# A change to a kernel

A Trainium2 kernel in Tile for eight cores. Each change is traced through the code before it is run; then its result is given, and at the end why.

## The inputs

From the reference program:

~~~python
kernel_name = 'mk_prb_d1_jaxref_r2_24aaca'
_drawn_inputs = setup_float32
def setup_float32(seed: int=0):
    np.random.seed(seed)
    _w = jnp.asarray
    def _L0_attn_setup():
        import jax, jax.numpy as jnp
        import numpy as np
        EMB = 512
        HEADS = 16
        HEAD_DIM = EMB // HEADS
        key = jax.random.key(0)
        ks = jax.random.split(key, 5)
        B, N = (2, 1024)
        x = jax.random.normal(ks[0], (B, N, EMB), dtype=jnp.float32)
        lim_qkv = 1.0 / np.sqrt(EMB)
        qkv_w = jax.random.uniform(ks[1], (3 * EMB, EMB), minval=-lim_qkv, maxval=lim_qkv, dtype=jnp.float32)
        qkv_b = jax.random.uniform(ks[2], (3 * EMB,), minval=-lim_qkv, maxval=lim_qkv, dtype=jnp.float32)
        proj_w = jax.random.uniform(ks[3], (EMB, EMB), minval=-lim_qkv, maxval=lim_qkv, dtype=jnp.float32)
        proj_b = jax.random.uniform(ks[4], (EMB,), minval=-lim_qkv, maxval=lim_qkv, dtype=jnp.float32)
        return {'x': x, 'qkv_w': qkv_w, 'qkv_b': qkv_b, 'proj_w': proj_w, 'proj_b': proj_b}
    _L0_attn_in = _L0_attn_setup()
    def _L0_ffn_setup():
        import jax, jax.numpy as jnp
        import numpy as np
        TOP_K = 2
        key = jax.random.key(0)
        ks = jax.random.split(key, 6)
        B, S, D, E = (8, 2048, 512, 8)
        s = 1.0 / np.sqrt(D)
        return {'x': jax.random.normal(ks[0], (B, S, D), dtype=jnp.float32), 'Wr': jax.random.normal(ks[1], (D, E), dtype=jnp.float32) * s, 'br': jnp.zeros((E,), dtype=jnp.float32), 'W1': jax.random.normal(ks[2], (E, D, D), dtype=jnp.float32) * s, 'b1': jnp.zeros((E, D), dtype=jnp.float32), 'W2': jax.random.normal(ks[3], (E, D, D), dtype=jnp.float32) * s, 'b2': jnp.zeros((E, D), dtype=jnp.float32)}
    _L0_ffn_in = _L0_ffn_setup()
    _d = {'L0_attn_x': _L0_attn_in['x'], 'L0_attn_qkv_w': _L0_attn_in['qkv_w'], 'L0_attn_qkv_b': _L0_attn_in['qkv_b'], 'L0_attn_proj_w': _L0_attn_in['proj_w'], 'L0_attn_proj_b': _L0_attn_in['proj_b'], 'L0_ffn_Wr': _L0_ffn_in['Wr'], 'L0_ffn_br': _L0_ffn_in['br'], 'L0_ffn_W1': _L0_ffn_in['W1'], 'L0_ffn_b1': _L0_ffn_in['b1'], 'L0_ffn_W2': _L0_ffn_in['W2'], 'L0_ffn_b2': _L0_ffn_in['b2']}
    _x0 = _d['L0_attn_x']
    _d['L0_attn_x'] = jax.random.normal(jax.random.fold_in(jax.random.key(0), 1), (4, 2048, 512), dtype=_x0.dtype)
    del _x0
    return _d
def setup_float32(seed=0):
    import zlib
    import numpy as np
    out = dict(_drawn_inputs(seed))
    spreads = {'L0_ffn_br': (0.0, 0.1), 'L0_ffn_b1': (0.0, 0.1), 'L0_ffn_b2': (0.0, 0.1)}
    factors = {'L0_attn_qkv_w': 3.531, 'L0_attn_qkv_b': 4.175, 'L0_attn_proj_b': 3.037}
    for name, (base, spread) in spreads.items():
        noise = np.random.default_rng([zlib.crc32(name.encode()), seed]).standard_normal(out[name].shape)
        drawn = base * np.exp(spread * noise) if base else spread * noise
        out[name] = jnp.asarray(drawn.astype(out[name].dtype))
    for name, factor in factors.items():
        out[name] = (out[name] * factor).astype(out[name].dtype)
    return out
def setup_inputs():
    return {k: jnp.asarray(v).astype(jnp.bfloat16) for k, v in setup_float32(0).items()}
~~~

## The kernel

This version passes the check below.

~~~python
import concourse.bass as bass
import concourse.tile as tile
from contextlib import ExitStack
from concourse import masks, mybir
F32 = mybir.dt.float32
BF16 = mybir.dt.bfloat16
I32 = mybir.dt.int32
U32 = mybir.dt.uint32
AF = mybir.ActivationFunctionType
ALU = mybir.AluOpType
AX = mybir.AxisListType
ACT = mybir.EngineType.Activation
PE = mybir.EngineType.PE
DVE = mybir.EngineType.DVE
PSUM = bass.MemoryType.PSUM
D = 512
OWN = 1024
QC = 256
EPS = 1e-5
SCALE = 32 ** -0.5
GAMMA = 70.0
REC_MAX = 1e30
def input_shard_spec():
    return {"L0_attn_x": (("core_a", "core_b"), None, None)}
def kernel(tc: tile.TileContext, ins: dict, outs: list) -> None:
    nc = tc.nc
    ins = {k: v[tuple(slice(None) for _ in v.shape)] for k, v in ins.items()}
    x = ins["L0_attn_x"]
    qkv_w, qkv_b = ins["L0_attn_qkv_w"], ins["L0_attn_qkv_b"]
    proj_w, proj_b = ins["L0_attn_proj_w"], ins["L0_attn_proj_b"]
    Wr, br = ins["L0_ffn_Wr"], ins["L0_ffn_br"]
    W1, b1 = ins["L0_ffn_W1"], ins["L0_ffn_b1"]
    W2, b2 = ins["L0_ffn_W2"], ins["L0_ffn_b2"]
    out = outs[0][:, :, :].flatten_outer_dims()
    pid = nc.sync.partition_id()
    half = pid % 2
    base_own = nc.sync.snap(half * OWN)
    base_oth = nc.sync.snap(OWN - half * OWN)
    partner = nc.s_assert_within(nc.sync.snap(pid + 1 - half * 2), 0, 7)
    with ExitStack() as st:
        st.enter_context(tc.manual_schedule(engines={PE, ACT, DVE}))
        const = st.enter_context(tc.tile_pool(name="const", bufs=1))
        work = st.enter_context(tc.tile_pool(name="work", bufs=2))
        lnp = st.enter_context(tc.tile_pool(name="lnp", bufs=3))
        pp = st.enter_context(tc.tile_pool(name="pp", bufs=4))
        pap = st.enter_context(tc.tile_pool(name="pap", bufs=4))
        shp = st.enter_context(tc.tile_pool(name="shp", bufs=1))
        qp = st.enter_context(tc.tile_pool(name="qp", bufs=6))
        xt = [const.tile([128, 2, D], BF16, name=f"x{i}") for i in range(4)]
        xt += [shp.tile([128, 2, D], BF16, name=f"x{i}", offset=16 * 1024 + (i - 4) * 2048) for i in range(4, 8)]
        def load_x(eng, i, bases):
            src = x[0, bass.ds(bases[i // 4] + (i % 4) * 256, 256), :]
            eng.dma_start(out=xt[i][:], in_=src.rearrange("(t p) d -> p t d", p=128))
        qw_v = qkv_w.rearrange("(b p) d -> p b d", p=128)
        wraw = shp.tile([128, 12, D], BF16, name="wraw", offset=0)
        praw = shp.tile([128, 4, D], BF16, name="praw", offset=12 * 1024)
        bases = [base_own, base_oth]
        nc.scalar.dma_start(out=wraw[:, 4, :], in_=qw_v[:, 4, :])
        for i in range(8):
            load_x(nc.sync, i, bases)
        epst = const.tile([128, 1], F32, name="epst")
        nc.gpsimd.memset(epst[:], EPS)
        warm = const.tile([128, 1], F32, name="warm")
        nc.scalar.activation(warm[:], epst[:], AF.Sqrt)
        ident = const.tile([128, 128], BF16, name="ident")
        masks.make_identity(nc, ident[:])
        qb = const.tile([128, 12], BF16, name="qb")
        nc.scalar.dma_start(out=qb[:], in_=qkv_b.rearrange("(b p) -> p b", p=128))
        nc.scalar.dma_start(out=wraw[:, 0, :], in_=qw_v[:, 0, :])
        for b in (8, 9):
            nc.scalar.dma_start(out=wraw[:, b, :], in_=qw_v[:, b, :])
        x0r = const.tile([1, D], BF16, name="x0r")
        nc.sync.dma_start(out=x0r[:], in_=x[0, 0:1, :])
        x0c = const.tile([128, 4], BF16, name="x0c")
        nc.sync.dma_start(out=x0c[:], in_=x[0, 0, :].rearrange("(k p) -> p k", p=128))
        wr = const.tile([128, 4, 8], BF16, name="wr")
        nc.sync.dma_start(out=wr[:], in_=Wr.rearrange("(k p) e -> p k e", p=128))
        brr = const.tile([1, 8], BF16, name="brr")
        nc.sync.dma_start(out=brr[:], in_=br.unsqueeze(0))
        for g in range(1, 4):
            for part in range(3):
                if part < 2 or g > 1:
                    nc.sync.dma_start(out=wraw[:, part * 4 + g, :], in_=qw_v[:, part * 4 + g, :])
        nc.sync.dma_start(out=praw[:], in_=proj_w.rearrange("(b p) d -> p b d", p=128))
        onesb = const.tile([128, 128], BF16, name="onesb")
        nc.gpsimd.memset(onesb[:], 1.0)
        halves = const.tile([128, 32], BF16, name="halves")
        nc.gpsimd.memset(halves[:], 0.5)
        selr = const.tile([128, 128], BF16, name="selr")
        nc.gpsimd.memset(selr[:], 0.0)
        blk = const.tile([128, 128], BF16, name="blk")
        nc.gpsimd.memset(blk[:], 0.0)
        for j in range(4):
            nc.gpsimd.memset(selr[32 * j:32 * j + 1, :], 1.0)
            nc.gpsimd.memset(blk[32 * j:32 * j + 32, 32 * j:32 * j + 32], 1.0)
        sel3 = const.tile([4, 128], BF16, name="sel3")
        nc.gpsimd.memset(sel3[:], 1.0)
        nc.gpsimd.memset(sel3[0:2, :], 2.0)
        qbf = const.tile([128, 8], F32, name="qbf")
        xnT = [const.tile([128, 4, 256], BF16, name=f"xnT{i}") for i in range(8)]
        xn, mvs, sds = {}, {}, {}
        st6s, rss, nms = {}, {}, {}
        def ln_stats(i):
            st6 = st6s[i] = lnp.tile([128, 2, 6], F32, name="st6")
            mvs[i] = lnp.tile([128, 2, 2], F32, name="mv")
            sds[i] = lnp.tile([128, 2], F32, name="sd")
        def ln_bn(i, t):
            nc.vector.bn_stats(st6s[i][:, t, :], xt[i][:, t, :])
        def ln_aggr(i):
            for t in range(2):
                nc.vector.bn_aggr(mvs[i][:, t, :], st6s[i][:, t, :])
        def ln_sqrt(i):
            nc.scalar.activation(sds[i][:], mvs[i][:, :, 1], AF.Sqrt, bias=epst[:])
        def ln_rs(i):
            rss[i] = lnp.tile([128, 2], F32, name="rs")
            nms[i] = lnp.tile([128, 2], F32, name="nm")
            nc.vector.reciprocal(rss[i][:], sds[i][:])
        def ln_apply(i):
            rs, nm = rss[i], nms[i]
            nc.vector.scalar_tensor_tensor(nm[:], mvs[i][:, :, 0], -1.0, rs[:], op0=ALU.mult, op1=ALU.mult)
            xn[i] = lnp.tile([128, 2, D], BF16, name="xn")
            nc.gpsimd.tensor_scalar(xn[i][:, 0, :], xt[i][:, 0, :], rs[:, 0:1], nm[:, 0:1], op0=ALU.mult, op1=ALU.add)
            nc.gpsimd.tensor_scalar(xn[i][:, 1, :], xt[i][:, 1, :], rs[:, 1:2], nm[:, 1:2], op0=ALU.mult, op1=ALU.add)
        def transpose_pair(ps, i):
            for t in range(2):
                for k in range(4):
                    nc.tensor.transpose(ps[:, k, t * 128:t * 128 + 128], xn[i][:, t, k * 128:k * 128 + 128], ident[:])
            yield
            nc.scalar.copy(xnT[i][:], ps)
        wT = const.tile([128, 12, 4, 128], BF16, name="wT")
        pT = const.tile([128, 4, D], BF16, name="pT")
        def w_transpose(ps, blks, cp):
            ps = ps.rearrange("p (j k c) -> p j k c", j=2, k=4)
            for j, b in enumerate(blks):
                for k in range(4):
                    nc.tensor.transpose(ps[:, j, k, :], wraw[:, b, k * 128:k * 128 + 128], ident[:])
            yield
            for j, b in enumerate(blks):
                cp(wT[:, b], ps[:, j])
        def p_transpose(ps, k0):
            ps = ps.rearrange("p (k c) -> p k c", k=2)
            for k in range(2):
                for b in range(4):
                    nc.tensor.transpose(ps[:, k, b * 128:b * 128 + 128], praw[:, b, (k0 + k) * 128:(k0 + k) * 128 + 128], ident[:])
            yield
            nc.vector.tensor_copy(pT[:, k0:k0 + 2, :], ps)
        QT, CR, sqq = {}, {}, {}
        KW = 1026
        KT = [const.tile([128, 2, KW], BF16, name=f"KT{g}") for g in range(4)]
        V = [const.tile([128, 2, 4, 2, 256], BF16, name=f"V{g}") for g in range(2)]
        kmx = [const.tile([128, 8], F32, name=f"kmx{g}") for g in range(4)]
        k2 = [const.tile([128, 1], F32, name=f"k2_{g}") for g in range(4)]
        sqk = {}
        def q_proj(ps, c, g):
            for k in range(4):
                nc.tensor.matmul(ps, wT[:, g, k, :], xnT[c][:, k, :], start=k == 0, stop=k == 3)
            yield
            QT[c, g] = qp.tile([128, QC], BF16, name="QT")
            nc.vector.tensor_scalar(QT[c, g][:], ps, qbf[:, g:g + 1], None, op0=ALU.add)
            sqq[c, g] = work.tile([128, QC], BF16, name="sqq", bufs=3)
            nc.vector.tensor_tensor(sqq[c, g][:], QT[c, g][:], QT[c, g][:], op=ALU.mult)
        def q_shift(ps, c, g):
            nc.tensor.matmul(ps, blk[:], sqq[c, g][:], start=True, stop=True)
            yield
            b = work.tile([128, QC], F32, name="qn")
            nc.vector.tensor_scalar(b[:], ps, k2[g][:], None, op0=ALU.mult)
            nc.vector.tensor_scalar(b[:].bitcast(I32), b[:].bitcast(I32), 1, None, op0=ALU.logical_shift_right)
            nc.vector.tensor_scalar(b[:].bitcast(I32), b[:].bitcast(I32), float(0x1FC00100), None, op0=ALU.add)
            CR[c, g] = qp.tile([128, QC], BF16, name="CR")
            nc.vector.tensor_scalar(CR[c, g][:], b[:], -1.01 / SCALE, GAMMA / SCALE, op0=ALU.mult, op1=ALU.add)
        def k_proj(ps, g, i, on_act=False):
            for k in range(4):
                nc.tensor.matmul(ps, wT[:, 4 + g, k, :], xnT[i][:, k, :], start=k == 0, stop=k == 3)
            yield
            dst = KT[g][:, i // 4, (i % 4) * 256:(i % 4) * 256 + 256]
            if on_act:
                nc.scalar.activation(dst, ps, AF.Identity, bias=qbf[:, 4 + g:5 + g])
            else:
                nc.vector.tensor_scalar(dst, ps, qbf[:, 4 + g:5 + g], None, op0=ALU.add)
            if not on_act:
                k_sq(g, i, nc.vector)
        def k_sq(g, i, eng):
            dst = KT[g][:, i // 4, (i % 4) * 256:(i % 4) * 256 + 256]
            sqk[g, i] = work.tile([128, 256], BF16, name="sqk", bufs=4)
            eng.tensor_tensor(sqk[g, i][:], dst, dst, op=ALU.mult)
        def k_norm(ps, g, i):
            nc.tensor.matmul(ps, blk[:], sqk[g, i][:], start=True, stop=True)
            yield
            nc.vector.tensor_reduce(kmx[g][:, i:i + 1], ps, op=ALU.max, axis=AX.X)
            if g == 0 and i == 7:
                nc.vector.tensor_reduce(k2[g][:], kmx[g][:], op=ALU.max, axis=AX.X)
                nc.vector.tensor_scalar(k2[g][:], k2[g][:], SCALE * SCALE, None, op0=ALU.mult)
            if g > 0 and i == 3:
                nc.vector.tensor_reduce(kf(g, 0), kmx[g][:, 0:4], op=ALU.max, axis=AX.X)
        def kf(g, h):
            return KT[g][:, h, 1024:1026].bitcast(F32)
        def gather(src, name, n):
            buf = shp.tile([128, 8, n], BF16, name=name, offset=16 * 1024)
            with tc.collective(replica_groups=[list(range(8))], shared_outs=[buf[:]], sems=1) as cc:
                (recv,) = cc.sems
                inc = cc.remote_dma_broadcast_einops(buf[:], src, remote_sem=recv, repeat="R p f -> S p R f")
                cc.wait_inc(recv, inc, acquire=[buf[:]])
            return buf[:, bass.ds(partner, 1), :].rearrange("p o f -> p (o f)")
        def k_share(g):
            nc.sync.dma_start(out=KT[g][:, 1, :], in_=gather(KT[g][:, 0, :], f"kb{g}", KW))
        def v_share(r):
            f = lambda h: V[1][:, h, 2 * r:2 * r + 2].rearrange("p a b c -> p (a b c)")
            nc.sync.dma_start(out=f(1), in_=gather(f(0), f"vb{r}", 1024))
        def k_max(g):
            nc.vector.tensor_tensor(k2[g][:], kf(g, 0), kf(g, 1), op=ALU.max)
            nc.vector.tensor_scalar(k2[g][:], k2[g][:], SCALE * SCALE, None, op0=ALU.mult)
        def v_proj(ps, gp, i, on_act=False):
            ps = ps.rearrange("p (t c) -> p t c", t=2)
            w = wT[:, 8 + 2 * gp:10 + 2 * gp].rearrange("p g k c -> p k g c")
            for t in range(2):
                for k in range(4):
                    nc.tensor.matmul(ps[:, t, :].rearrange("p (g c) -> p g c", g=2), xnT[i][:, k, t * 128:t * 128 + 128], w[:, k],
                                     start=k == 0, stop=k == 3)
            yield
            (nc.scalar.copy if on_act else nc.vector.tensor_copy)(V[gp][:, i // 4, i % 4], ps)
        def v_bias(ps):
            for k in range(4):
                nc.tensor.matmul(ps[0:1, :], qb[:, 8 + k:9 + k], pT[:, k, :], start=k == 0, stop=k == 3)
            yield
            nc.vector.tensor_copy(bvr[:], ps[0:1, :])
            nc.sync.dma_start(out=brow[1:2, :], in_=bvr[:])
        def routing(ps):
            st6 = const.tile([1, 6], F32, name="r_st")
            mv = const.tile([1, 2], F32, name="r_mv")
            rs = const.tile([1, 1], F32, name="r_rs")
            nc.vector.bn_stats(st6[:], x0r[:])
            nc.vector.bn_aggr(mv[:], st6[:])
            nc.scalar.activation(rs[:], mv[:, 1:2], AF.Sqrt, bias=epst[0:1, :])
            nc.vector.reciprocal(rs[:], rs[:])
            for k in range(4):
                nc.tensor.matmul(ps[0:1, 0:8], x0c[:, k:k + 1], wr[:, k, :], start=k == 0, stop=k == 3)
            for k in range(4):
                nc.tensor.matmul(ps[0:1, 8:16], onesb[:, 0:1], wr[:, k, :], start=k == 0, stop=k == 3)
            yield
            d = const.tile([1, 16], F32, name="r_d")
            nc.vector.tensor_copy(d[:], ps[0:1, 0:16])
            t1 = const.tile([1, 8], F32, name="r_t1")
            nc.vector.tensor_scalar(t1[:], d[:, 8:16], mv[:, 0:1], None, op0=ALU.mult)
            nc.vector.tensor_tensor(t1[:], d[:, 0:8], t1[:], op=ALU.subtract)
            nc.vector.tensor_scalar(t1[:], t1[:], rs[:], None, op0=ALU.mult)
            sc = const.tile([1, 8], F32, name="r_sc")
            nc.vector.tensor_tensor(sc[:], t1[:], brr[:], op=ALU.add)
            mx = const.tile([1, 8], F32, name="r_mx")
            ix = const.tile([1, 8], U32, name="r_ix")
            nc.vector.max(mx[:], sc[:])
            nc.vector.max_index(ix[:], mx[:], sc[:])
            load_experts(ix)
        w1t = [const.tile([128, 4, D], BF16, name=f"w1_{e}") for e in range(2)]
        w2t = [const.tile([128, 4, D], BF16, name=f"w2_{e}") for e in range(2)]
        b1t = [const.tile([128, 4], BF16, name=f"b1_{e}") for e in range(2)]
        b1f = [const.tile([128, 4], F32, name=f"b1f_{e}") for e in range(2)]
        brow = const.tile([4, D], BF16, name="brow")
        bvr = const.tile([1, D], BF16, name="bvr")
        def load_experts(ix):
            nc.sync.dma_start(out=brow[0:1, :], in_=proj_b.unsqueeze(0))
            rr = [nc.sync.value_load(ix[0:1, e:e + 1], min_val=0, max_val=7) for e in range(2)]
            for e in range(2):
                nc.sync.dma_start(out=w1t[e][:], in_=W1[bass.ds(rr[e], 1), :, :].rearrange("o (k p) f -> p (o k) f", p=128))
                nc.sync.dma_start(out=b1t[e][:], in_=b1[bass.ds(rr[e], 1), :].rearrange("o (k p) -> p (o k)", p=128))
            for e in range(2):
                nc.sync.dma_start(out=w2t[e][:], in_=W2[bass.ds(rr[e], 1), :, :].rearrange("o (k p) f -> p (o k) f", p=128))
                nc.sync.dma_start(out=brow[2 + e:3 + e, :], in_=b2[bass.ds(rr[e], 1), :])
        HT = [const.tile([128, 2, 2, 4, 128], BF16, name=f"HT{c}") for c in range(4)]
        def ffn1(ps, e, h2, c):
            ps = ps.rearrange("p (h t q) -> p h t q", h=2, t=2)
            if h2 == 0 and c == 0:
                nc.vector.tensor_copy(b1f[e][:], b1t[e][:])
            for h in range(2):
                hb = 2 * h2 + h
                for k in range(4):
                    nc.tensor.matmul(ps[:, h].rearrange("p t q -> p (t q)"), w1t[e][:, k, hb * 128:hb * 128 + 128], xnT[c][:, k, :],
                                     start=k == 0, stop=k == 3)
            yield
            nc.vector.tensor_tensor(HT[c][:, :, e, 2 * h2:2 * h2 + 2, :].rearrange("p t h q -> p h t q"), ps,
                                    b1f[e][:, 2 * h2:2 * h2 + 2].unsqueeze(2).unsqueeze(3).broadcast_to([128, 2, 2, 128]), op=ALU.add)
        def gelu(c):
            sl = HT[c][:].rearrange("p a b c d -> p (a b c d)")
            nc.scalar.activation(sl, sl, AF.Gelu)
        def res(c, t):
            return HT[c][:, t].rearrange("p a b c -> p (a b c)").bitcast(F32)
        def ffn2(ps, c, t, part):
            if part == 0:
                nc.tensor.matmul(ps, sel3[:], brow[:], start=True, stop=False)
            for k in range(4):
                nc.tensor.matmul(ps, HT[c][:, t, part, k, :], w2t[part][:, k, :], start=False, stop=part == 1 and k == 3)
            yield
            if part == 1:
                nc.vector.scalar_tensor_tensor(res(c, t), ps, 0.5, xt[c][:, t, :], op0=ALU.mult, op1=ALU.add)
        OT = [const.tile([128, 4, QC], BF16, name=f"OT{c}") for c in range(4)]
        T2 = const.tile([128, QC], F32, name="T2")
        nc.gpsimd.memset(T2[:], 0.0)
        fl = const.tile([128, 2], F32, name="fl")
        Pt, PA, S = {}, {}, {}
        def qk(n, c, g, i):
            S[n] = [psS.tile([128, 2, 512], F32, name="S") for _ in range(2)]
            for j in range(4):
                sl = slice(32 * j, 32 * j + 32)
                nc.tensor.matmul(S[n][j // 2][:, j % 2, :].rearrange("p (b q) -> p b q", b=2), selr[sl, :],
                                 CR[c, g][sl, :].unsqueeze(1).broadcast_to([32, 2, QC]),
                                 start=True, stop=False, skip_group_check=True)
            for kb in range(2):
                for j in range(4):
                    sl = slice(32 * j, 32 * j + 32)
                    o = (i % 4) * 256 + kb * 128
                    nc.tensor.matmul(S[n][j // 2][:, j % 2, kb * 256:kb * 256 + 256], KT[g][sl, i // 4, o:o + 128],
                                     QT[c, g][sl, :], start=False, stop=True, skip_group_check=True)
        def expo(n):
            Pt[n] = pp.tile([128, 4, 2, QC], BF16, name="P")
            for h in range(2):
                nc.scalar.activation(Pt[n][:, 2 * h:2 * h + 2].rearrange("p j b q -> p j (b q)"), S[n][h][:], AF.Exp, scale=SCALE)
        def padd(n):
            PA[n] = pap.tile([128, 4, QC], BF16, name="PA")
            nc.vector.tensor_tensor(PA[n][:], Pt[n][:, :, 0, :], Pt[n][:, :, 1, :], op=ALU.add)
        def av(n, g, i, acc):
            for kb in range(2):
                for j in range(4):
                    nc.tensor.matmul(acc[32 * j:32 * j + 32, 0:256], V[g // 2][:, i // 4, i % 4, kb, (g % 2) * 128 + 32 * j:(g % 2) * 128 + 32 * j + 32],
                                     Pt[n][:, j, kb, :], start=i == 0 and kb == 0, stop=i == 7 and kb == 1, skip_group_check=True)
        def sums(n, i, acc):
            for j in range(4):
                nc.tensor.matmul(acc[32 * j:32 * j + 32, 256:512], halves[:], PA[n][:, j, :],
                                 start=False, stop=i == 7, skip_group_check=True)
        def attn_end(c, g, acc, last=False, check=True):
            asb = work.tile([128, 2, QC], F32, name="asb")
            rec = work.tile([128, QC], F32, name="rec")
            nc.vector.tensor_scalar(asb[:, 1, :], acc[:, 256:512], 1e-36, None, op0=ALU.max)
            nc.vector.tensor_copy(asb[:, 0, :], acc[:, 0:256])
            for h in range(2):
                sl = slice(h * 128, h * 128 + 128)
                nc.vector.reciprocal(rec[:, sl], asb[:, 1, sl])
                (nc.vector if last else nc.gpsimd).tensor_tensor(OT[c][:, g, sl], asb[:, 0, sl], rec[:, sl], op=ALU.mult)
            if last:
                nc.vector.tensor_reduce(fl[:, 1:2], rec[:], op=ALU.max, axis=AX.X)
            elif check:
                nc.gpsimd.tensor_tensor(T2[:], T2[:], rec[:], op=ALU.add)
        mine = {}
        def proj(ps, c, t):
            if t == 0:
                mine[c] = work.tile([128, 2 * D + 2], BF16, name="mine")
            for k in range(4):
                nc.tensor.matmul(ps, OT[c][:, k, t * 128:t * 128 + 128], pT[:, k, :], start=k == 0, stop=k == 3)
            yield
            nc.vector.scalar_tensor_tensor(mine[c][:, t * D:t * D + D], ps, 0.5, res(c, t), op0=ALU.mult, op1=ALU.add)
        def emit_out(c, flags=False):
            n = 2 * D + (2 if flags else 0)
            ev = shp.tile([128, 8, n], BF16, name=f"ev{c}", offset=(c % 2) * 16 * 1024)
            with tc.collective(replica_groups=[list(range(8))], shared_outs=[ev[:]], sems=1) as cc:
                (recv,) = cc.sems
                inc = cc.remote_dma_broadcast_einops(ev[:], mine[c][:, 0:n], remote_sem=recv, repeat="R p f -> S p R f")
                cc.wait_inc(recv, inc, acquire=[ev[:]])
            for r in range(8):
                dst = out[r * OWN + c * 256:r * OWN + c * 256 + 256, :].rearrange("(t p) d -> p t d", p=128)
                nc.sync.dma_start(out=dst, in_=ev[:, r, 0:2 * D].rearrange("p (t d) -> p t d", t=2))
            return ev
        NV = 5
        with tc.tile_pool(name="ps0", bufs=1, space=PSUM) as ps0:
            def run(*gens):
                for gen in gens:
                    next(gen)
                for gen in gens:
                    next(gen, None)
            def tl(name, shape=(128, 256), dt=F32, bufs=1):
                return ps0.tile(list(shape), dt, name=name, bufs=bufs)[:]
            run(w_transpose(tl("w", [128, 1024], BF16), [4], nc.scalar.copy))
            for i in range(13):
                if 1 <= i < 9:
                    ln_rs(i - 1)
                if i < 8:
                    ln_stats(i)
                    ln_bn(i, 0)
                if 1 <= i < 9:
                    ln_apply(i - 1)
                if i < 8:
                    ln_bn(i, 1)
                    ln_aggr(i)
                if 4 <= i < 12:
                    k_sq(0, i - 4, nc.gpsimd)
                if 5 <= i:
                    run(k_norm(tl("N", bufs=1), 0, i - 5))
                if 2 <= i < 10:
                    run(transpose_pair(tl("x", [128, 4, 256], BF16, 2), i - 2))
                if 3 <= i < 11:
                    run(k_proj(tl("K", bufs=2), 0, i - 3, on_act=True))
                if i < 8:
                    ln_sqrt(i)
                if i == 1:
                    nc.vector.tensor_copy(qbf[:], qb[:, 0:8])
                    run(w_transpose(tl("w", [128, 1024], BF16), [0, 8], nc.scalar.copy))
                if i == 3:
                    run(q_proj(tl("N", bufs=1), 0, 0))
                if i == 4:
                    run(w_transpose(tl("w", [128, 1024], BF16), [9], nc.scalar.copy))
                if i == 9:
                    rt = routing(tl("w", [128, 1024], BF16).bitcast(F32))
                    next(rt)
                    nc.scalar.activation(warm[:], epst[:], AF.Exp)
                if 5 <= i and i - 5 < NV:
                    run(v_proj(tl("V", [128, 512], bufs=2), 0, i - 5, on_act=True))
            run(q_shift(tl("N", bufs=1), 0, 0))
            next(rt, None)
        psS = st.enter_context(tc.tile_pool(name="psS", bufs=3, space=PSUM, reuse_waits="tile"))
        psB = st.enter_context(tc.tile_pool(name="psB", bufs=1, space=PSUM, reuse_waits="tile"))
        bank = [psB.tile([128, 512], F32, name=f"bk{i}") for i in range(2)]
        work_q = []
        def add(due, cost, half, fn, *a):
            work_q.append((due, cost, half, fn, a))
        def h_w(bk, blks):
            return w_transpose(bk.bitcast(BF16), blks, nc.vector.tensor_copy)
        def h_p(bk, k0):
            return p_transpose(bk.bitcast(BF16), k0)
        f1 = [(e, h2, c) for e in range(2) for h2 in range(2) for c in range(4)]
        def add_q(c, g):
            add(g * 4 + c - 0.6, 530, True, q_proj, c, g)
            add(g * 4 + c - 0.4, 130, True, q_shift, c, g)
        for i in range(NV, 8):
            add(0, 1050, False, v_proj, 0, i)
        for g in range(3):
            add_q(1, g)
            ks = 4 * g + (2 if g == 0 else 1.5)
            add(ks, 530, False, h_w, (4 + g + 1, g + 1))
            fill = [(1050, False, ffn1) + t for t in f1[:(5, 6, 5)[g]]]
            f1 = f1[(5, 6, 5)[g]:]
            if g == 1:
                fill += [(530, False, h_p, 0), (530, False, h_p, 2), (1050, False, v_bias)]
            if g == 0:
                fill[0:0] = [(260, False, h_w, (10, 11))] + [(1050, False, v_proj, 1, i) for i in range(4)]
            if g == 2:
                pass
            for i in range(4):
                add(ks, 530, True, k_proj, g + 1, i)
            add_q(2, g)
            for i in range(4):
                add(ks, 130, True, k_norm, g + 1, i)
            add(ks, 0, None, k_share, g + 1)
            add_q(3, g)
            for j, w in enumerate(fill):
                add(4 * g + 4 if g < 2 else 10, *w)
                if g == 0 and j in (2, 4):
                    add(4 * g + 4, 0, None, v_share, j // 2 - 1)
            add(4 * g + 3.4, 0, None, k_max, g + 1)
            add_q(0, g + 1)
        for c in range(1, 4):
            add_q(c, 3)
        N = 128
        order = [(c, g, i) for g in range(4) for c in range(4) for i in range(8)]
        acc_of = lambda n: bank[(n // 8) % 2]
        qk(0, *order[0])
        credit, CT = 0, 700
        work_q.sort(key=lambda w: w[0])
        issued, pend = {}, []
        def ready(n, w, force):
            due, cost, half, fn, a = w
            if pend:
                return fn is ffn2 and a == pend[0]
            if fn is ffn2:
                return a[2] == 0 and (force or n % 8 != 1)
            if fn is k_norm:
                return (k_proj, a) in issued and (force or issued[k_proj, a] < n)
            if fn is q_shift:
                return (q_proj, a) in issued and (a[1] == 0 or (k_max, (a[1],)) in issued) and (force or issued[q_proj, a] < n)
            if fn is q_proj:
                return sum(f is q_proj and (q_shift, b) not in issued for f, b in issued) < 2
            if fn is k_share:
                return all((k_norm, (a[0], i)) in issued for i in range(4))
            if fn is v_share:
                return all((v_proj, (1, 2 * a[0] + i)) in issued for i in range(2))
            if fn is k_max:
                return (k_share, a) in issued and (force or issued[k_share, a] < n - 9)
            return True
        def run_items(n, force=False):
            bk = bank[(n // 8 + (n % 8 > 1)) % 2]
            gens, h, total, now = [], 0, 0, []
            while h < 2:
                w = next((w for w in work_q if ready(n, w, force)), None)
                if w is None:
                    break
                due, cost, half, fn, a = w
                if h and (half is not True or total + cost > 1100):
                    break
                work_q.remove(w)
                if half is None:
                    fn(*a)
                    issued[fn, a] = n
                    continue
                if fn is ffn2:
                    pend[:] = [(a[0], a[1], 1)] if a[2] == 0 else []
                gen = fn(bk[:, h * 256:h * 256 + 256] if half else bk[:], *a)
                next(gen)
                gens.append(gen)
                now.append((fn, a))
                total += cost
                h += 1 if half else 2
            for gen in gens:
                next(gen, None)
            for f in now:
                issued[f] = n
            return total
        for n in range(N + 4):
            u, i = n // 8, n % 8
            if n == 80:
                for c in range(4):
                    gelu(c)
                for c in range(4):
                    for t in range(2):
                        for part in range(2):
                            add(12 + c, 1050 + 260 * (part == 0), False, ffn2, c, t, part)
                work_q.sort(key=lambda w: w[0])
            if n < N:
                expo(n)
            if 1 <= n <= N:
                padd(n - 1)
            if n % 2 == 0 and n >= 2:
                for m in (n - 2, n - 1):
                    if m < N:
                        av(m, order[m][1], order[m][2], acc_of(m))
                for m in (n - 3, n - 2):
                    if 0 <= m < N:
                        sums(m, order[m][2], acc_of(m))
                        if order[m][2] == 7:
                            c, g, _ = order[m]
                            if m == N - 1:
                                nc.vector.tensor_reduce(fl[:, 0:1], T2[:], op=ALU.max, axis=AX.X)
                            attn_end(c, g, acc_of(m), last=m == N - 1)
                            if g == 3 and c < 3:
                                work_q[0:0] = [(0, 1050, False, proj, (c, 0)), (0, 1050, False, proj, (c, 1)), (0, 0, None, emit_out, (c,))]
            if n < N:
                left, pace = 0, 0
                for w in work_q:
                    left += w[1]
                    if w[0] > u:
                        pace = max(pace, left / max(1, (w[0] - u) * 8 - i))
                credit = min(credit + pace, 2500)
                if work_q and i != 2 and (credit > (0 if i % 2 else CT) or work_q[0][0] <= u or (pend and i == 1)):
                    credit -= run_items(n)
                if i == 7:
                    while work_q and work_q[0][0] <= u + 1:
                        print("forced", u, work_q[0][3].__name__)
                        credit -= run_items(n, True)
            if n + 1 < N:
                qk(n + 1, *order[n + 1])
        while work_q:
            run_items(N - 1, True)
        for t in range(2):
            for _ in proj(bank[t][:], 3, t):
                pass
        nc.vector.tensor_tensor(mine[3][:, 2 * D:2 * D + 2].bitcast(F32), fl[:, 0:1], fl[:, 1:2], op=ALU.max)
        ev = emit_out(3, flags=True)
        fm = const.tile([128, 1], F32, name="fm")
        nc.vector.tensor_reduce(fm[:], ev[:, :, 2 * D:2 * D + 2].bitcast(F32).rearrange("p r o -> p (r o)"), op=ALU.max, axis=AX.X)
        fb = const.tile([128, 1], BF16, name="fb")
        nc.vector.tensor_scalar(fb[:], fm[:], REC_MAX, None, op0=ALU.is_gt)
        fc = const.tile([1, 1], I32, name="fc")
        nc.tensor.matmul(bank[0][0:1, 0:1], fb[:], onesb[:, 0:1], start=True, stop=True)
        nc.vector.tensor_scalar(fc[:], bank[0][0:1, 0:1], 1.0, None, op0=ALU.min)
        unsafe = nc.values_load(fc[0:1, 0:1], min_val=0, max_val=1)
        with tc.If(unsafe > 0):
            for c in range(4):
                for g in range(4):
                    for _ in q_proj(bank[0][:, 0:256], c, g):
                        pass
                    mq = work.tile([128, 2, 4, 2], F32, name="mq")
                    for t in range(2):
                        for j in range(4):
                            sl = slice(32 * j, 32 * j + 32)
                            for h in range(2):
                                sp = psS.tile([128, 2, 512], F32, name="S")
                                for a in range(2):
                                    nc.tensor.matmul(sp[:, a, :], QT[c, g][sl, t * 128:t * 128 + 128],
                                                     KT[g][sl, h, a * 512:a * 512 + 512], start=True, stop=True)
                                nc.vector.tensor_reduce(mq[:, t, j, h:h + 1], sp[:].rearrange("p a n -> p (a n)"), op=ALU.max, axis=AX.X)
                    ct = work.tile([128, 2, 4, 32], BF16, name="ct")
                    nc.vector.memset(ct[:], 0.0)
                    nc.vector.tensor_tensor(mq[:, :, :, 0], mq[:, :, :, 0], mq[:, :, :, 1], op=ALU.max)
                    nc.vector.tensor_scalar(ct[:, :, :, 0], mq[:, :, :, 0], -1.0, None, op0=ALU.mult)
                    CR[c, g] = qp.tile([128, QC], BF16, name="CR")
                    tp = bank[1][:].bitcast(BF16)
                    for t in range(2):
                        nc.tensor.transpose(tp[:, t * 128:t * 128 + 128], ct[:, t].rearrange("p h z -> p (h z)"), ident[:])
                    nc.vector.tensor_copy(CR[c, g][:], tp[:, 0:256])
                    for i in range(8):
                        n = N + (c * 4 + g) * 8 + i
                        qk(n, c, g, i)
                        expo(n)
                        padd(n)
                        av(n, g, i, bank[0])
                        sums(n, i, bank[0])
                    attn_end(c, g, bank[0], check=False)
                for t in range(2):
                    for _ in proj(bank[t][:], c, t):
                        pass
                emit_out(c)
~~~

## The check

Each version is built for the chip and then run in the instruction-level simulator with its race detector on. The run must end, and the outputs must be finite and agree with the reference within bounds. A version can fail by a data race, a semaphore race, a deadlock, NaN or inf, wrong values, a read of memory that it has not written, or a refusal by the build. The simulator fills memory that was never written with NaN and refuses most reads of bytes that still belong to an earlier tile. Tile gives a tile its slot at its first write; tiles of one tag take their slots in the order in which the code first writes them, while other ready work may be reordered; a deadlock over slots is found when the kernel is built. The race detector takes semaphore waits and drains, with what follows from them, as order. Queue order serves between TensorE's matmuls and transposes, except in the row-tile case below; on another engine it does not order a compute instruction's write after an earlier compute instruction's read, whatever the distance. It also counts as data races, when nothing orders them, two engines on one PSUM bank and 32-partition quadrant, reads included; two matmuls from different row tiles of one tiling mode into one bank and quadrant; and two Pool instructions in which different Q7 cores both read or both write the same 16 partitions, the cores being counted from each operand's start partition. A wait on an engine's compute instruction covers its earlier compute instructions. Most reads of SBUF or PSUM bytes last written under another tensor's name are refused, padding included.

## Change 1, to the kernel above

~~~diff
--- before.py
+++ after.py
@@ -450,7 +450,7 @@
         order = [(c, g, i) for g in range(4) for c in range(4) for i in range(8)]
         acc_of = lambda n: bank[(n // 8) % 2]
         qk(0, *order[0])
-        credit, CT = 0, 700
+        credit, CT = 0, 1500
         work_q.sort(key=lambda w: w[0])
         issued, pend = {}, []
         def ready(n, w, force):
@@ -472,11 +472,11 @@
             if fn is k_max:
                 return (k_share, a) in issued and (force or issued[k_share, a] < n - 9)
             return True
-        def run_items(n, force=False):
+        def run_items(n, force=False, small=False):
             bk = bank[(n // 8 + (n % 8 > 1)) % 2]
             gens, h, total, now = [], 0, 0, []
             while h < 2:
-                w = next((w for w in work_q if ready(n, w, force)), None)
+                w = next((w for w in work_q if ready(n, w, force) and not (small and w[1] > 200)), None)
                 if w is None:
                     break
                 due, cost, half, fn, a = w
@@ -534,9 +534,15 @@
                     left += w[1]
                     if w[0] > u:
                         pace = max(pace, left / max(1, (w[0] - u) * 8 - i))
-                credit = min(credit + pace, 2500)
-                if work_q and i != 2 and (credit > (0 if i % 2 else CT) or work_q[0][0] <= u or (pend and i == 1)):
-                    credit -= run_items(n)
+                credit = min(credit + pace, 3500)
+                if n == 80:
+                    for _ in range(6):
+                        credit -= run_items(n)
+                elif work_q and i != 2:
+                    if i % 2:
+                        credit -= run_items(n)
+                    else:
+                        credit -= run_items(n, small=credit < CT)
                 if i == 7:
                     while work_q and work_q[0][0] <= u + 1:
                         print("forced", u, work_q[0][3].__name__)
~~~

### Trace

1. Hunks in order.
   - `CT` goes from 700 to 1500.
   - `run_items` gains `small`, which filters the pick with `not (small and w[1] > 200)`.
   - The credit cap goes from 2500 to 3500.
   - At n == 80 six calls of `run_items` are made.
   - At other steps with i != 2, odd i always calls `run_items(n)`, and even i calls it with `small=credit < CT`. The old gate on credit, due time and `pend and i == 1` is gone.
   - Touched: order of work items, banks `bk0`/`bk1`, tags QT, CR, sqq, sqk and mine. No shape, semaphore or index is edited.

2. n == 80 and its bank. u = 10 and i = 0, so `bank[(n // 8 + (n % 8 > 1)) % 2]` is bank[0]. Unit 9 (n 72 to 79) accumulates in bank[1], and unit 8's `attn_end` ran at n = 74. `av(80)` enters bank[0] only at n = 82. All six calls therefore use a bank that no attention unit holds. Each call is full-bank or up to two halves, and its DVE reads are traced before the next call writes (`ffn2` part 0 has none, and its part 1 adds to the same group), so Tile orders them.

3. Can the pair of `ffn2` parts be split across banks? Part 0 opens the group with `start=True` and sets `pend`; part 1 adds with `start=False`. While `pend` is set, `ready` admits only that part 1. A small even step finds it too dear (1050 > 200) and breaks, issuing nothing. Part 0 is refused at `n % 8 != 1` unless forced, and i == 1 now always calls `run_items(n)`. So a part 0 from i = 7 or i = 0 gets its part 1 at i = 1, before the bank flips at i = 2. The accumulate flags, which the Trainium skill (PSUM) says chip hardware does not guard, stay paired.

4. Are `ffn1` and `gelu` still ordered? The last fill has due 10. At u = 9, i = 7, the loop `while work_q and work_q[0][0] <= u + 1` still drains everything with due up to 10, so `HT` is complete before n = 80.

5. Can running early exhaust the six QT or CR slots? `q_proj` allows fewer than two unshifted before starting, and `q_shift` for g > 0 needs `k_max`, ten steps after `k_share`. Work before unit 10 holds about 30 full-bank items (3 + 4 `v_proj`, 4 `h_w`, 16 `ffn1`, 2 `h_p`, 1 `v_bias`) and about 23 half items, near 42 calls. There are 40 odd steps in n = 0..79, plus even steps with credit. Work thus finishes about when unit 10 begins. At u = 10, live QT tiles are at most those of units 10 to 15, six. A seven-deep lead would need (3,3) projected during unit 9, which this count makes unlikely, though not excluded.

6. Does the small filter reorder anything that needs its predecessor? The items with cost at most 200 are `q_shift`, `k_norm`, `k_share`, `v_share`, `k_max` and `emit_out`. The first five have explicit tests in `ready`:
   - `k_norm` needs `(k_proj, a) in issued`.
   - `q_shift` needs its `q_proj` and `k_max`.
   - `k_share` needs four `k_norm`.
   - `v_share` needs two `v_proj`.
   - `k_max` needs `k_share`.

   `emit_out` has none and falls through to `return True`. Only its queue position protected it.

7. Follow `emit_out`. After unit 12 (c = 0, g = 3), `attn_end` comes at n = 106 (i = 2), where m = n - 3 = 103. That step inserts `proj (0,0)` cost 1050, `proj (0,1)` cost 1050 and `emit_out (0,)` cost 0 at the head. At i = 2 nothing runs.
   - n = 107, i = 3: `pend` is empty, since i = 1 closes it, so `run_items(n)` takes `proj(0,0)`. It creates `mine[0]` and writes columns 0 to 511. Being full-bank, it ends the call.
   - n = 108, i = 4: `run_items(n, small=credit < CT)`. If credit is below 1500, `proj(0,1)` is filtered out by 1050 > 200, and the first admitted item is `emit_out(0)`.

8. What is credit at n = 108? At n = 80 it is at most 3500 and six calls follow.
   - With `ffn2` at 1310 and 1050 alternating, they subtract about 7000, leaving about -3500 or lower. If some of the six are cheaper q items, more `ffn2` remains to be charged later.
   - Total `ffn2` cost is 8 × 2360 = 18880, plus up to about 3300 of q items.
   - Odd steps then spend about 1100 each without consulting credit, so the remaining 14000 or so goes by about n = 107.
   - Pace is left over time to the due date. It starts near 14000 / 40 = 350, or somewhat more for the nearest items, and falls as the queue shortens ahead of schedule. It becomes 0 when nothing with a later due remains.
   - Twenty-odd steps therefore add at most about 8000 to 10000 against 14000 spent.
   - `proj(0,0)` subtracts 1050 more at n = 107.

   Credit at n = 108 is thus negative, far below 1500, and `small` is True. The same holds at n = 116 and n = 124, with little left to earn pace from.

9. Consequence. `emit_out(0)` sends `mine[c][:, 0:n]` with n = 1024. Columns 512 to 1023 come from `proj(ps, c, 1)`, which writes `mine[c][:, t * D:t * D + D]` and is issued only at n = 109. Tag `mine` has two slots, and `mine[0]` is its first tile, so nothing wrote that half under any name the code shows. Tile orders the later write after the read, so this is no race: the broadcast reads bytes never written, on every schedule. The old loop always took the head of the queue, so `emit_out` followed both projections.

10. Could `mine` be missing altogether? i = 3 always runs `proj(c,0)` first, so the dictionary entry exists and tracing does not stop with a key error.

11. Ranking. The certain fault is the read of the unwritten second half of `mine[0]`, repeated for c = 1 and 2. NaN in outputs would be the same fault seen later. A slot deadlock from the run-ahead of q items is possible but not supported by the count. The forecast is a read of memory never written.

Verdict before the run: it reads memory that it has not written, or goes out of bounds (chance of passing: 5 in 100).

### Result

The version read memory that it had not written, or went out of bounds.

~~~text
concourse.bass_interp.WorkerFailure: Worker process crashed during simulation: 4 (exit code 1), 7 (exit code 1)
Worker 4 raised RuntimeError: Attempt to read data for sbuf tensor mine_4861 (id: 460) accessed memory that's partially uninitialized
(The other workers' errors are in this exception's `raised`, and on stderr.)
~~~

## Trying a fix

Steps 6, 7 and 9 found this fault: worker 4's partially uninitialized `mine_4861` fits a tile holding only `proj(c, 0)` when `small` lets `emit_out` pass `proj(c, 1)`. A repair must make `emit_out` wait for both projections; `ready` already holds such tests.

~~~diff
--- before.py
+++ after.py
@@ -472,4 +472,6 @@
             if fn is k_max:
                 return (k_share, a) in issued and (force or issued[k_share, a] < n - 9)
+            if fn is emit_out:
+                return all((proj, (a[0], t)) in issued for t in range(2))
             return True
         def run_items(n, force=False, small=False):
~~~

Both projections are then traced before each broadcast: c = 0 at n = 107 and 109, its send at n = 110; c = 2 ends at n = 126 or in the final drain. The projections stay ahead in the queue, so no loop can starve. Two `mine` slots still suffice, since each send precedes the tile two later. Remaining risk is a race hidden by the crash; the build had already accepted the QT order before n = 108. Chance of passing: 84 in 100.

The patched version passed the check.

The run confirms that holding `emit_out` until both projections are issued cures the fault; the patched version was not run on a chip. The patch adds only the order that the data need, and small steps may still issue other cheap items. "c = 0 at n = 107 and 109, its send at n = 110" assumes a small step at n = 108. With credit of at least `CT`, `proj(0,1)` would go at n = 108; the pass does not show which.

## Why change 1 failed

The rule comes from the code: a picker that skips some items keeps the order between a skipped item and a later one that it may take only where `ready` states it. The old `run_items` took the first item that `ready` admitted, and `proj` and `emit_out` all fell to `return True`, so their insertion order alone protected the send. A chip would be harmed too: by the printed order each core would send half a tile before it is computed, and output rows would be wrong (not run).

The trace in hindsight. The forecast was right. Steps 6, 7 and 9 decided it.

Step 5 miscounts: "near 42 calls". Its own 30 full-bank items and about 23 halves leave out `q_shift` and `k_norm`, whose costs of 130 also fill calls; no call total follows.

Step 8's credit is an estimate, not a run of the loop; its sign at n = 108 was guessed from rounded sums, and "on every schedule" in step 9 leans on it. The result shows that credit was below `CT` at an even step after one of units 12 to 14, since only a small step can skip `proj (c, 1)`.

Step 3 inverts a test: `a[2] == 0 and (force or n % 8 != 1)` admits part 0 when `n % 8 != 1` and refuses it, unless forced, at n % 8 == 1. Its conclusion about the pairs stands. Step 9's "The old loop always took the head of the queue" is too strong: the old loop took the first item that `ready` admitted, which for these three items came to the same order.

The slot doubt of step 5 is settled for build and simulator: the failing version reached simulation, and the patched version passed.

To carry over. When a work-list picker gains a filter that skips items instead of stopping at the head, check every item that the filter lets through for a predecessor that the filter can skip and that only list position enforced. An item whose readiness test is a bare `return True` is the plainest case; a test that names only some of the predecessors is another.
